# A change to a kernel

A Trainium2 kernel in Tile. Each change is traced through the code before it is run; then its result is given, and at the end why.

## The inputs

From the reference program:

~~~python
kernel_name = 'mk_perceiver_d2_seqx_r4_71cb23'
~~~

The reference program's inputs, by name, type and shape:

~~~text
x: float32 [2, 256, 256]
ctx_512: float32 [2, 4096, 128]
L0_xattn_Wq: float32 [256, 256]
L0_xattn_Wkv: float32 [512, 128]
L0_xattn_Wo: float32 [256, 256]
L0_attn_conv_w: float32 [256, 1, 4]
L0_attn_conv_b: float32 [256]
L0_attn_A: float32 [256, 16]
L0_attn_Bp_w: float32 [16, 256]
L0_attn_Bp_b: float32 [16]
L0_attn_Cp_w: float32 [16, 256]
L0_attn_Cp_b: float32 [16]
L0_attn_D: float32 [256]
L0_attn_gate_w: float32 [256, 256]
L0_attn_gate_b: float32 [256]
L0_attn_out_w: float32 [256, 256]
L0_attn_out_b: float32 [256]
L0_attn_ln_g: float32 [256]
L0_attn_ln_b: float32 [256]
L0_ffn_w_freq_real: float32 [256, 256]
L0_ffn_w_freq_imag: float32 [256, 256]
L0_ffn_bias: float32 [256]
L1_xattn_Wq: float32 [256, 256]
L1_xattn_bq: float32 [256]
L1_xattn_Wk: float32 [128, 256]
L1_xattn_bk: float32 [256]
L1_xattn_Wv: float32 [128, 256]
L1_xattn_bv: float32 [256]
L1_attn_wq: float32 [256, 256]
L1_attn_bq: float32 [256]
L1_attn_wk: float32 [256, 256]
L1_attn_bk: float32 [256]
L1_attn_wv: float32 [256, 256]
L1_attn_bv: float32 [256]
L1_attn_wo: float32 [256, 256]
L1_attn_bo: float32 [256]
L1_ffn_W1: float32 [8, 1024, 256]
L1_ffn_W2: float32 [8, 256, 1024]
L1_ffn_Wr: float32 [8, 256]
~~~

## The kernel

This version passes the check below. Parts that the changes do not touch are left out, as marked.

~~~python
import math
from contextlib import ExitStack
from itertools import chain
import concourse.bass as bass
import concourse.tile as tile
from concourse import mybir
from concourse.masks import make_identity
F32 = mybir.dt.float32
AF = mybir.ActivationFunctionType
ALU = mybir.AluOpType
AX = mybir.AxisListType
P = 128
B, NQ, D = 2, 256, 256
NT = B * NQ // P
NC, CD = 4096, 128
H, DH = 16, 16
NG = 4
VW = DH + 1
NS = 16
E, FF = 8, 1024
NF = FF // P
TOP_Q = min(NQ, max(1, int(math.log(NQ))))
TOP_E = 2
EPS = 1e-5
BOUND = 1e30
LOWEST = -3.0e38
# ... lines 27 to 45 left out
def layers(ctx: ExitStack, tc: tile.TileContext, d: dict, out: bass.AP, general: bool):
    nc = tc.nc
    pool = lambda name, bufs: tc.tile_pool(name=name, bufs=bufs)
    const = ctx.enter_context(pool("const", 1))
    acts = ctx.enter_context(pool("acts", 1))
    small = ctx.enter_context(pool("small", 4))
    big = ctx.enter_context(pool("big", 1))
# ... lines 53 to 57 left out
    def bank(name):
        return ps1.tile([P, 512], F32, tag="bank", name=name)
    def sums_bank(name):
        return psa.tile([P, 512], F32, tag="av", name=name)
    def large(tag, name):
        return big.tile([P, 4096], F32, tag=tag, name=name)
    def banks(name):
        return ps2.tile([P, 2, 512], F32, tag="banks", name=name)
    ident = const.tile([P, P], F32, tag="ident", name="ident")
# ... lines 67 to 69 left out
    def load(name, shape, src, eng=None):
# ... lines 71 to 78 left out
    ctxT = [large(f"ctx{b}", f"ctxT{b}") for b in range(B)]
# ... lines 80 to 102 left out
    wo0, bcw, gate_w, out_w, x1_wq, x1_wkT, x1_wv, a1_wq, a1_wk, a1_wv, a1_wo, wr = (
        const.tile([P, d[n].shape[0] // P, d[n].shape[1]], F32, tag=n, name=n)
# ... lines 105 to 109 left out
    bcb = const.tile([P, 2 * NS], F32, tag="l0_bcb", name="l0_bcb")
    nrow = d["rows"].shape[0]
    rows = const.tile([P, nrow, D], F32, tag="rows", name="rows")
    a1_qb = const.tile([P, NG], F32, tag="a1_qb", name="a1_qb")
    a1_kb = const.tile([P, NG], F32, tag="a1_kb", name="a1_kb")
    def late(t, *src):
        def load(behind):
            nc.gpsimd.tensor_copy(t[:, 0, :1] if len(t.shape) == 3 else t[:, :1], behind)
# ... lines 118 to 120 left out
    def ctxT1(c):
        o = ctxT[1][:, c * NC // 4 : (c + 1) * NC // 4]
        return late(o, (o, d["ctxT"][1, :, c * NC // 4 : (c + 1) * NC // 4]))
    LATE = [ctxT1(c) for c in range(4)] + [
        late(t, (t, d[n].rearrange("(c p) n -> p c n", p=P)))
        for t, n in (
            (wo0, "l0_wo"), (bcw, "l0_bcw"), (gate_w, "l0_gate_w"), (out_w, "l0_out_w"), (cols, "cols"),
            (x1_wq, "x1_wq"), (x1_wkT, "x1_wkT"), (x1_wv, "x1_wv"), (a1_wq, "a1_wq"), (a1_wk, "a1_wk"),
            (a1_wv, "a1_wv"), (a1_wo, "a1_wo"), (wr, "moe_wr"),
        )
    ] + [
        late(bcb, (bcb, d["l0_bcb"].rearrange("n o -> (n o)").partition_broadcast(P))),
        late(
            rows,
            (rows, d["rows"].rearrange("r e -> (r e)").partition_broadcast(P).rearrange("p (r e) -> p r e", r=nrow)),
        ),
        late(a1_qb, (a1_qb, d["a1_qb"]), (a1_kb, d["a1_kb"])),
    ]
    OUT_B, LN_G, LN_B, FFN_B, X1_BV, A1_BV, A1_BO = range(7)
    CONV_W, CONV_B, SKIP, GATE_B, X1_BQ, X1_BK, LOG_A = 0, 4, 5, 6, 7, 8, 9
    in_order = [False]
    class Engine:
        def __init__(self, engine):
            self.engine = engine
        def __getattr__(self, name):
            def call(*args, **kw):
# ... lines 147 to 153 stand in the diff
        ve.tensor_scalar_add(r, mv[:, :, 1], EPS)
        ve.reciprocal(r, r)
        yield
        se.activation(r, r, AF.Sqrt)
        yield
        return r
    def rstd_by_vector(mv):
        n = mv.shape[1]
        v = small.tile([P, n], F32, tag="rstd", name="var")
        r = small.tile([P, n], F32, tag="rstd", name="rstd")
        t = small.tile([P, n], F32, tag="rstd", name="rt")
        ve.tensor_scalar_add(v, mv[:, :, 1], EPS)
        i32 = mybir.dt.int32
        ve.tensor_scalar(r.bitcast(i32), v.bitcast(i32), -0.5, float(0x5F3759DF), ALU.mult, ALU.add)
        yield
        for _ in range(4):
            ve.scalar_tensor_tensor(t, r, -0.5, r, ALU.mult, ALU.mult)
            ve.tensor_mul(t, t, v)
            ve.scalar_tensor_tensor(r, t, 1.5, r, ALU.add, ALU.mult)
            yield
        return r
    def normalised(src, dst, rstd_of=rstd_of):
        n = src.shape[1]
        st = small.tile([P, n, 6], F32, tag="bnst", name="bnst")
        mv = small.tile([P, n, 2], F32, tag="bnmv", name="bnmv")
# ... lines 179 to 182 left out
        r = yield from rstd_of(mv)
        for t in range(n):
            ve.tensor_scalar(
                dst[:, t, :], src[:, t, :], mv[:, t, 0:1], r[:, t : t + 1], ALU.subtract, ALU.mult
            )
            yield
    def turned(src, dst, ps):
        for c in range(2):
            for t in range(2):
                te.transpose(
# ... lines 193 to 197 left out
    XN = lambda b: acts.tile([P, 2, D], F32, tag=f"xn{b}", name=f"xn{b}")
    XNT = lambda b: acts.tile([P, 2, NQ], F32, tag=f"xnT{b}", name=f"xnT{b}")
    def of(b):
        return x[:, 2 * b : 2 * b + 2, :]
# ... lines 202 to 204 left out
    def project_rows(ps, src, t, w):
        for c in range(2):
            te.matmul(
                ps, lhsT=src[:, c, t * P : (t + 1) * P], rhs=w[:, c, :], start=(c == 0), stop=(c == 1)
            )
    def lowest_of(m, negm):
        for qt in range(2):
            ve.tensor_scalar_mul(negm[:, qt, :, 0], m(qt), -1.0)
    def lower(q, negm, ps):
        for qt in range(2):
            te.transpose(
                ps[:, qt * P : (qt + 1) * P], negm[:, qt, :, :].rearrange("p j r -> p (j r)"), ident
            )
        yield
        ve.tensor_tensor(q, q, ps[:, :NQ], ALU.add)
        yield
    def add_rows(b, src, w, bank):
        srcT = XNT(b)
        yield from turned(src, srcT, bank("ps_tr"))
        ps = bank("ps_wo")
        for t in range(2):
            project_rows(ps[:, t * D : (t + 1) * D], srcT, t, w)
            yield HOLD
        ve.tensor_tensor(of(b), of(b), ps.rearrange("p (t e) -> p t e", t=2), ALU.add)
        yield
# ... lines 230 to 237 left out
    above = route.tile([P, P], F32, tag="above", name="above")
    ones = route.tile([P, P], F32, tag="ones", name="ones")
# ... lines 240 to 246 left out
    def route_constants(zeros):
# ... lines 248 to 252 left out
        for t, step, base in ((first_slot, P, 0), (rank, -1, E), (further, 1, 0), (beyond, ROOM, P)):
            nc.gpsimd.iota(
                t, pattern=[[step, t.shape[1]]], base=base, channel_multiplier=0, allow_small_or_imprecise_dtypes=True
# ... lines 256 to 261 left out
    sp, U, STATE = {}, {}, {}
# ... lines 263 to 290 left out
        ps = bank("ps_wqT")
# ... lines 292 to 299 left out
        ps = bank("ps_maps")
# ... lines 301 to 320 left out
    def state_prologue(b, bank):
        yield from add_rows(b, O[b], wo0, bank)
        xn = XN(b)
        yield from normalised(of(b), xn, rstd_of if b else rstd_by_vector)
        xnT = XNT(b)
# ... lines 326 to 328 left out
        part = lambda i, c: main[:, i * 512 : (i + 1) * 512].rearrange("p (c n) -> p c n", c=c)
# ... lines 330 to 333 left out
        if b:
            more = STATE["more"][:, 1536:]
# ... lines 336 to 388 left out
        ps = bank("ps_ut")
# ... lines 390 to 493 left out
    def state_epilogue(b, bank):
# ... lines 495 to 497 left out
        ve.tensor_tensor(a["xn"], a["xn"], rows[:, OUT_B, :].unsqueeze(1).to_broadcast([P, 2, D]), ALU.add)
        yield
        y = a["ub"][0]
        ps = bank("ps_y0")
# ... lines 502 to 507 left out
        for c in range(2):
            ve.scalar_tensor_tensor(
                y[:, c, :], a["u"][:, c, :], cols[:, c, SKIP : SKIP + 1], ps[:, c * NQ : (c + 1) * NQ],
                ALU.mult, ALU.add,
# ... lines 512 to 515 left out
        st = small.tile([P, 2, 6], F32, tag="bnst", name="bnst")
        mv = small.tile([P, 2, 2], F32, tag="bnmv", name="bnmv")
        ps = bank("ps_z")
        for t in range(2):
            project_rows(ps[:, t * D : (t + 1) * D], y, t, out_w)
            yield HOLD
        zs = [a["xn"][:, t, :] for t in range(2)]
        for t in range(2):
            ve.tensor_tensor(zs[t], zs[t], ps[:, t * D : (t + 1) * D], ALU.add)
# ... lines 525 to 529 left out
        r = yield from (rstd_of if b else rstd_by_vector)(mv)
        zg = a["ub"][1]
        for t in range(2):
            ve.scalar_tensor_tensor(
                zg[:, t, :], zs[t], mv[:, t, 0:1], rows[:, LN_G, :], ALU.subtract, ALU.mult
            )
            ve.scalar_tensor_tensor(
                x[:, 2 * b + t, :], zg[:, t, :], r[:, t : t + 1], x[:, 2 * b + t, :], ALU.mult, ALU.add
            )
            yield
    def spectral_layer(b, bank):
        xn = XN(b)
        yield from normalised(of(b), xn)
        xnT = XNT(b)
        yield from turned(xn, xnT, bank("ps_tr"))
        ve.tensor_tensor(of(b), of(b), rows[:, FFN_B, :].unsqueeze(1).to_broadcast([P, 2, D]), ALU.add)
        yield
        ps = bank("ps_s")
        for t in range(2):
            project_rows(ps[:, t * D : (t + 1) * D], xnT, t, spectral)
# ... lines 550 to 560 stand in the diff
        yield from turned(xn, xnT, bank("ps_tr"))
        qk = XN(b)[:, 0, :]
        ps = bank("ps_qk")
        for c in range(2):
            te.matmul(ps[:, :NQ], lhsT=qk_w[:, c, :], rhs=xnT[:, c, :], start=(c == 0), stop=(c == 1))
        yield
        ve.tensor_scalar(qk, ps[:, :NQ], qk_b[:, :1], None, ALU.add)
        yield
        qb = small.tile([P, 2], F32, tag="qb", name="qb")
        ps = bank("ps_qb")
        for t in range(2):
            for c in range(2):
                te.matmul(
                    ps[:, t : t + 1], lhsT=xnT[:, c, t * P : (t + 1) * P], rhs=qk_b[:, 1 + c : 2 + c],
                    start=(c == 0), stop=(c == 1),
                )
# ... lines 577 to 585 stand in the diff
            mp = small.tile([P, NC // 512], F32, tag="mp1", name="mp1")
            for c in range(NC // 512):
                ps = bank("ps_s1")
                s = slice(c * 512, (c + 1) * 512)
                te.matmul(ps, lhsT=qk[:, t * P : (t + 1) * P], rhs=ctxT[b][:, s], start=True, stop=True)
                yield
                ve.tensor_scalar(p[:, s], ps, 1.0, None, ALU.mult, ALU.max, accum_out=mp[:, c : c + 1])
                yield
                if c % 2 and exps:
                    exps.pop(0)()
                    yield
            m = small.tile([P, 1], F32, tag="m1", name="m1")
            ve.reduce_max(m, mp, axis=AX.X)
            ve.tensor_add(m, m, qb[:, t : t + 1])
            nb = small.tile([P, 1], F32, tag="nb", name="nb")
            ve.tensor_sub(nb, qb[:, t : t + 1], m)
            parts = small.tile([P, 4], F32, tag="rsp", name="rsp")
            for c in range(4):
                s = slice(c * NC // 4, (c + 1) * NC // 4)
                exps.append(
                    lambda s=s, c=c: se.activation(p[:, s], p[:, s], AF.Exp, bias=nb, accum_out=parts[:, c : c + 1])
                )
            return parts
        parts = []
        for t in range(2):
            parts.append((yield from scores(t)))
        while exps:
            exps.pop(0)()
            yield
        for t in range(2):
# ... lines 616 to 623 stand in the diff
        def weigh(k2, pT):
            for c in range(2):
                k = 2 * k2 + c
                te.matmul(
                    av[:, :NQ], lhsT=nat[b][:, k, :], rhs=pT[:, c, :], start=(k == 0), stop=(k == NC // P - 1)
                )
        for k2 in range(NC // P // 2):
            ps = bank("ps_pt")
            for c in range(2):
                k = (2 * k2 + c) * P
                for t in range(2):
                    te.transpose(ps[:, (2 * c + t) * P : (2 * c + t + 1) * P], pr[t][:, k : k + P], ident)
            yield
            at = b * 1536 + k2 % 2 * 512
            pT = STATE["more"][:, at : at + 512].rearrange("p (c q) -> p c q", c=2)
            if k2 % 2:
                se.copy(pT, ps.rearrange("p (c q) -> p c q", c=2))
            else:
                ve.tensor_copy(pT, ps.rearrange("p (c q) -> p c q", c=2))
            yield
            if waiting:
                weigh(*waiting)
            waiting = (k2, pT)
            yield
        weigh(*waiting)
        yield
# ... lines 650 to 685 stand in the diff
            project(ps[:, :NQ], a1_wq, gs, xnT)
            project(ps[:, NQ:], a1_wk, gs, xnT)
            yield
# ... lines 689 to 834 stand in the diff
    qk = large("Q", "qk")
    QT = [qk[:, g * NT * P : (g + 1) * NT * P] for g in range(NG)]
    KCS = [qk[:, (NG + i) * 512 : (NG + i + 1) * 512] for i in range(4)]
    head = large("V1", "head")
    if not general:
        KCS = [head[:, 2048 + i * 512 : 2048 + (i + 1) * 512] for i in range(4)] + KCS
    XNS = {}
    def normal(b):
        if b:
            xn, xnT = XN(1), XNT(0)
        else:
            xn = head[:, : 2 * D].rearrange("p (t e) -> p t e", t=2)
            xnT = head[:, 2 * D : 4 * D].rearrange("p (c n) -> p c n", c=2)
        XNS[b] = xnT
        for _ in normalised(of(b), xn, rstd_by_vector if b else rstd_of):
            yield
        ps = bank("ps_tr")
        for c in range(2):
            for t in range(2):
                te.transpose(ps[:, c * NQ + t * P : c * NQ + (t + 1) * P], xn[:, t, c * P : (c + 1) * P], ident)
        if not b:
            yield
        ve.tensor_copy(xnT.rearrange("p c n -> p (c n)"), ps)
        yield
    def queries(g, b):
        ps = bank("ps_q")
        project(ps[:, :NQ], wq0, slice(g * P, (g + 1) * P), XNS[b])
        ve.tensor_scalar_mul(QT[g][:, b * NQ : (b + 1) * NQ], ps[:, :NQ], DH**-0.5)
    groups = [(b, g) for b in range(B) for g in range(NG)]
    NK = NC // P
    STEPS = NK // 2
    HW = 8 * VW
    chunks = NC // 512
    SEEN = P
    VT, KC, AV = {}, {}, {}
    KB = [large(f"K{i}", f"KB{i}") for i in range(3)]
    wkc = one.tile([P, H * DH], F32, tag="wkc", name="wkc")
    def blank(i, first=0):
# ... lines 873 to 875 left out
    def keys(h2, c, copy, n=1):
        b, half = divmod(h2, 2)
        ps = bank("ps_k") if n == 1 else banks("ps_k")
# ... lines 879 to 888 left out
    def place(G, c):
        kc = KC[G // 2, c]
        for j in range(4):
            at = 64 * (G % 2) + 16 * j
# ... lines 893 to 895 left out
    def values_of(h2, k4, copy, n=1):
        b, half = divmod(h2, 2)
        if k4 == 0:
            vt = big.tile([P, NK * HW + 16], F32, tag=f"V{half}", name="V")
# ... lines 900 to 902 left out
        ps = bank("ps_v") if n == 1 else banks("ps_v")
# ... lines 904 to 944 left out
        for _ in lower(QT[g][:, b * NQ : (b + 1) * NQ], negm, bank("ps_negm")):
# ... lines 946 to 963 left out
    def weigh(n, p):
        G, kp = divmod(n, STEPS)
        b, g = groups[G]
        vt = VT[2 * b + g // 2]
        if kp == 0:
            AV[G] = sums_bank("av")
        for c in range(2):
            for j in range(4):
                at = (2 * kp + c) * HW + (4 * (g % 2) + j) * VW
                te.matmul(
                    AV[G][32 * j : 32 * j + 32, :NQ],
                    lhsT=vt[:, at : at + 32],
                    rhs=p[:, j, c * NQ : (c + 1) * NQ],
                    start=(kp == 0 and c == 0),
                    stop=(kp == STEPS - 1 and c == 1),
                )
        if kp == STEPS - 1:
            av = AV[G]
            AV[G] = XNT(1)[:, 0, :] if G % 2 else one.tile([P, NQ], F32, tag="av", name="av")
            ve.tensor_copy(AV[G], av[:, :NQ])
    def finished(G):
        b, g = groups[G]
        ps = bank("ps_o")
        for qt in range(2):
            te.transpose(ps[:, qt * P : (qt + 1) * P], AV[G][:, qt * P : (qt + 1) * P], ident)
        o = ps[:, : 2 * P].rearrange("p (q j r) -> p q j r", q=2, r=32)[:, :, :, :VW]
        if not general:
            two = XN(1)[:, :, : 8 * VW].rearrange("p i (q j r) -> p i q j r", q=2, r=VW)
            whole, o, same = o, two[:, 0], two[:, 1]
            ve.tensor_scalar(o, whole, BOUND, -BOUND, ALU.min, ALU.max)
            ve.tensor_tensor(same, o, whole, ALU.is_equal)
            ve.tensor_reduce(bounded[:, G : G + 1], same, axis=AX.XYZ, op=ALU.min)
        f = small.tile([P, 2, 4], F32, tag="af", name="f")
        ve.reciprocal(f, o[:, :, :, DH])
        ve.tensor_tensor(
            O[b][:, :, 4 * DH * g : 4 * DH * (g + 1)].rearrange("p q (j r) -> p q j r", r=DH),
            o[:, :, :, :DH],
            f.unsqueeze(3).to_broadcast([P, 2, 4, DH]),
            ALU.mult,
        )
# ... lines 1004 to 1010 stand in the diff
    def run(steps):
        for _ in steps:
            pass
    def compact_keys():
        se.copy(
            wkc.rearrange("p (h r) -> p h r", r=DH),
            wk0[:, 0, :].rearrange("p (h r) -> p h r", r=32)[:, :, 1 : 1 + DH],
        )
    def first_keys():
        ps = banks("ps_k")
        for c in range(2):
            te.matmul(
                ps[:, c, :], lhsT=wk0[:, 0, :P], rhs=ctxT[0][:, c * 512 : (c + 1) * 512], start=True, stop=True
            )
        se.activation(KB[0][:, :1024], ps.rearrange("p c n -> p (c n)"), AF.Identity, bias=one0)
    blank(0, 1024)
    if general:
        for f in LATE:
            f(x[:, 0, :1])
        route_constants(O[1][:, 0, :])
# ... lines 1031 to 1034 left out
        for b in range(B):
            run(normal(b))
            for g in range(NG):
                queries(g, b)
        for G in range(len(groups)):
            if G % 2 == 0:
# ... lines 1041 to 1045 left out
                for k4 in range(NK // 4):
                    values_of(G // 2, k4, ve.tensor_copy)
# ... lines 1048 to 1054 left out
    else:
# ... lines 1056 to 1081 left out
        ps = sums_bank("ps_warm")
        for _ in range(8):
# ... lines 1084 to 1086 left out
        for _ in range(4):
# ... lines 1088 to 1090 left out
        for _ in range(3):
# ... lines 1092 to 1100 left out
        keys(0, 0, se.copy, 2)
        nxt = greatest(0)
        next(nxt)
        values_of(0, 2, se.copy, 2)
        run(nxt)
        other = normal(1)
        for n in range(NM):
# ... lines 1108 to 1113 left out
            if n:
                weigh(n - 1, P_OF(n - 1))
            if n in behind:
                behind[n]()
            if n >= 68 and i not in (3, 9, 11):
                states_on()
            if n >= 20:
                next(other, None)
            if i == 3 and G:
                finished(G - 1)
            if i == 9 and G + 1 < len(groups):
                nxt = greatest(G + 1)
            if i >= 9 and G + 1 < len(groups):
                next(nxt, None)
                if i == 11:
                    run(nxt)
        weigh(NM - 1, P_OF(NM - 1))
        finished(len(groups) - 1)
        for _ in states:
            pass
        in_order[0] = False
    first_banks.close()
# ... lines 1136 to 1141 stand in the diff
    HOMES = ("ctx0", "ctx1", "Q", "K0", "K2", "K1", "V1")
    halves, weights = [], {}
    def home():
        w = large(HOMES[len(halves) // 2], "w")
        halves.extend((w[:, : 2 * FF], w[:, 2 * FF :]))
    def load_half(k, j, i, e, at):
        src = d[("moe_w1", "moe_w2")[i]]
        src = src[e] if isinstance(e, int) else src[bass.ds(e, 1)].rearrange("o k f -> (o k) f")
        w = halves[at].rearrange("p (c f) -> p c f", c=NF if i else 2)
        nc.sync.dma_start(out=w, in_=src.rearrange("(c p) f -> p c f", p=P))
        weights[k, j, i] = w, at
    LOADED = len(HOMES)
    xn5 = const.tile([P, NT, D], F32, tag="l0_wq", name="xn5")
    count = const.tile([P, P], F32, tag="l0_wv", name="count")
    nc.gpsimd.iota(count, pattern=[[1, P]], base=1, channel_multiplier=0, allow_small_or_imprecise_dtypes=True)
    logits = const.tile([P, NT, E], F32, tag="logits", name="logits")
    def router(b, bank):
        yield from normalised(of(b), xn5[:, 2 * b : 2 * b + 2, :])
        xnT = XNT(b)
        yield from turned(xn5[:, 2 * b : 2 * b + 2, :], xnT, bank("ps_tr"))
        ps = bank("ps_r")
        for t in range(2):
            project_rows(ps[:, t * E : (t + 1) * E], xnT, t, wr)
        yield
        ve.tensor_copy(logits[:, 2 * b : 2 * b + 2, :], ps[:, : 2 * E].rearrange("p (t e) -> p t e", e=E))
        yield
    def later(*what):
# ... lines 1169 to 1183 stand in the diff
    in_order[0] = True
    for which in "" if general else ORDER:
        next(streams[which], None)
    for which in "mba":
        for _ in streams[which]:
# ... lines 1189 to 1195 stand in the diff
            load_half(e, 0, i, e, 2 * e + i)
    in_order[0] = False
    with pool("ffn", 1) as one:
        gathered = large("P", "gathered")
        room = big.tile([P, 4368], F32, tag="V0", name="room")
        warm = small.tile([P, 1], F32, tag="warm", name="warm")
        nc.scalar.activation(warm, xn5[:, NT - 1, :1], AF.Exp, scale=0.0)
        picked = one.tile([P, NT + 1, E], F32, tag="picked", name="picked")
        nc.vector.memset(picked[:, NT, :], 0.0)
        def at_work(n):
            ps = bank("ps_work")
            for _ in range(n):
                te.matmul(ps[:, :D], lhsT=ident, rhs=rows[:, LN_G, :], start=True, stop=True)
        over_t = lambda t: t.unsqueeze(1).to_broadcast([P, NT, E])
        over_e = lambda t: t.unsqueeze(2).to_broadcast([P, NT, E])
        lg = logits
        best = one.tile([P, TOP_E, NT], F32, tag="best", name="best")
        sel = one.tile([P, TOP_E, NT, E], F32, tag="sel", name="sel")
        rest = one.tile([P, NT, E], F32, tag="rest", name="rest")
        f = one.tile([P, NT], F32, tag="fr", name="fr")
        for i in range(TOP_E):
            of_these = rest if i else lg
            nc.vector.reduce_max(best[:, i, :], of_these, axis=AX.X)
            nc.vector.tensor_tensor(sel[:, i, :, :], of_these, over_e(best[:, i, :]), ALU.is_equal)
            nc.vector.tensor_tensor(sel[:, i, :, :], sel[:, i, :, :], over_t(rank), ALU.mult)
            nc.vector.reduce_max(f, sel[:, i, :, :], axis=AX.X)
            nc.vector.tensor_tensor(sel[:, i, :, :], over_t(rank), over_e(f), ALU.is_equal)
            if i + 1 < TOP_E:
                nc.vector.scalar_tensor_tensor(rest, sel[:, i, :, :], LOWEST, lg, ALU.mult, ALU.add)
        nc.vector.tensor_add(picked[:, :NT, :], sel[:, 0, :, :], sel[:, 1, :, :])
        in_order[0] = True
        at_work(4)
        ps = bank("ps_n")
        te.matmul(
            ps[:, : (NT + 1) * E], lhsT=above, rhs=picked.rearrange("p t e -> p (t e)"), start=True, stop=False
        )
        for t in range(NT):
            te.matmul(
# ... lines 1234 to 1243 left out
        number = one.tile([P, NT, E], F32, tag="number", name="number")
        nc.vector.scalar_tensor_tensor(number, pos, 1.0, picked[:, :NT, :], ALU.add, ALU.mult)
        def direct(k):
            S = gathered[:, 2048 + k * 512 : 2048 + (k + 1) * 512].rearrange("p (t n) -> p t n", t=NT)
# ... lines 1248 to 1259 left out
        more = one.tile([P, E], F32, tag="more", name="more")
# ... lines 1261 to 1264 left out
        nc.vector.reduce_sum(more, over, axis=AX.X)
# ... lines 1266 to 1271 left out
        slot = one.tile([P, NT, E], F32, tag="slot", name="slot")
# ... lines 1273 to 1277 left out
        both = one.tile([P, TOP_E, NT], F32, tag="both", name="both")
        nc.vector.reduce_sum(both, two, axis=AX.X)
        at = one.tile([P, TOP_E, NT], mybir.dt.int32, tag="at", name="at")
# ... lines 1281 to 1293 left out
        before = one.tile([P, PARTS, E], F32, tag="before", name="before")
# ... lines 1295 to 1301 left out
        nc.vector.reduce_sum(who, before, axis=AX.X)
# ... lines 1303 to 1324 left out
        nc.vector.reduce_sum(sm, pe, axis=AX.X)
# ... lines 1326 to 1338 left out
        def turn(k):
# ... lines 1340 to 1372 left out
        def gather_parts(k):
            room_of(k)
            for i in range(2):
# ... lines 1376 to 1378 left out
                copy = nc.scalar.copy if i else nc.vector.tensor_copy
# ... lines 1380 to 1423 left out
        def collect(i, t):
            row = gathered[:, (i * NT + t) * D : (i * NT + t + 1) * D]
# ... lines 1426 to 1435 left out
        def blocks(k0, k1, used, turned=lambda k: None):
# ... lines 1437 to 1458 left out
        def next_weights(k, i):
            for j in range(1 if k < E else PART):
                if wanted:
                    block, part, which, e = wanted.pop(0)
# ... lines 1463 to 1506 left out
def _laid_out(i):
# ... lines 1508 to 1526 left out
    return {
# ... lines 1528 to 1535 left out
        "cols": np.concatenate(
# ... lines 1537 to 1543 left out
            axis=1,
# ... lines 1545 to 1590 left out
~~~

## The check

Each version is built for the chip and then run in the instruction-level simulator with its race detector on. The run must end, and the outputs must be finite and agree with the reference within bounds. A version can fail by a data race, a semaphore race, a deadlock, NaN or inf, wrong values, a read of memory that it has not written, or a refusal by the build. The simulator fills memory that was never written with NaN and refuses most reads of bytes that still belong to an earlier tile. Tile gives a tile its slot at its first write; tiles of one tag take their slots in the order in which the code first writes them, while other ready work may be reordered; a deadlock over slots is found when the kernel is built.

## Change 1, to the kernel above

~~~diff
--- before.py
+++ after.py
@@ -147,7 +147,7 @@
                 i = getattr(self.engine, name)(*args, **kw)
                 return tc.keep_in_program_order(i) if in_order[0] else i
             return call
-    te, ve, se = Engine(nc.tensor), Engine(nc.vector), Engine(nc.scalar)
+    te, ve, se, ge = (Engine(e) for e in (nc.tensor, nc.vector, nc.scalar, nc.gpsimd))
     def rstd_of(mv):
         n = mv.shape[1]
         r = small.tile([P, n], F32, tag="rstd", name="rstd")
@@ -550,11 +550,11 @@
             yield
         ve.tensor_tensor(of(b), of(b), ps.rearrange("p (t e) -> p t e", t=2), ALU.add)
         yield
-    nat, X1 = {}, {}
+    nat = {}
     def context_rows(b):
         nat[b] = large("K0" if b else "Q", f"nat{b}").rearrange("p (k c) -> p k c", c=CD)
         nc.sync.dma_start(out=nat[b], in_=d["ctx"][b].rearrange("(k p) c -> p k c", p=P))
-    def context_scores(b, bank):
+    def context_queries(b, bank):
         xn = XN(b)
         yield from normalised(of(b), xn)
         xnT = XNT(b)
@@ -577,9 +577,25 @@
         yield
         ve.tensor_scalar(qb, ps[:, :2], qk_b[:, 3:4], None, ALU.add)
         yield
+        return qk, qb
+    def context_out(b, oT, rec, bank):
+        ps = bank("ps_o1")
+        for t in range(2):
+            te.matmul(
+                ps[:, t * D : (t + 1) * D], lhsT=oT[:, t * P : (t + 1) * P], rhs=x1_wv[:, 0, :],
+                start=True, stop=True,
+            )
+        yield
+        for t in range(2):
+            ve.scalar_tensor_tensor(
+                x[:, 2 * b + t, :], ps[:, t * D : (t + 1) * D], rec[:, t : t + 1], x[:, 2 * b + t, :],
+                ALU.mult, ALU.add,
+            )
+        yield
+    def exact_context(b, bank):
+        qk, qb = yield from context_queries(b, bank)
         pr = [large(tag, "pr") for tag in (("V0", "P") if b else ("K1", "V1"))]
         rec = small.tile([P, 2], F32, tag="rec", name="rec")
-        X1[b] = pr, rec
         exps = []
         def scores(t):
             p = pr[t]
@@ -616,8 +632,6 @@
             ve.reduce_sum(rec[:, t : t + 1], parts[t], axis=AX.X)
         ve.reciprocal(rec, rec)
         yield
-    def context_sums(b, bank):
-        pr, rec = X1[b]
         ve.tensor_tensor(of(b), of(b), rows[:, X1_BV, :].unsqueeze(1).to_broadcast([P, 2, D]), ALU.add)
         av = bank("av1")
         waiting = None
@@ -650,36 +664,145 @@
         oT = XNT(b)[:, 0, :]
         ve.tensor_copy(oT, av[:, :NQ])
         yield
-        ps = bank("ps_o1")
+        yield from context_out(b, oT, rec, bank)
+    def context_layer(b, bank):
+        qk, qb = yield from context_queries(b, bank)
+        ve.tensor_tensor(of(b), of(b), rows[:, X1_BV, :].unsqueeze(1).to_broadcast([P, 2, D]), ALU.add)
+        m = small.tile([P, 2], F32, tag="mx1", name="mx1")
+        ps = bank("ps_first")
         for t in range(2):
             te.matmul(
-                ps[:, t * D : (t + 1) * D], lhsT=oT[:, t * P : (t + 1) * P], rhs=x1_wv[:, 0, :],
-                start=True, stop=True,
+                ps[:, t * P : (t + 1) * P], lhsT=qk[:, t * P : (t + 1) * P], rhs=ctxT[b][:, :P], start=True, stop=True
             )
         yield
-        for t in range(2):
-            ve.scalar_tensor_tensor(
-                x[:, 2 * b + t, :], ps[:, t * D : (t + 1) * D], rec[:, t : t + 1], x[:, 2 * b + t, :],
-                ALU.mult, ALU.add,
+        ve.reduce_max(m, ps[:, : 2 * P].rearrange("p (t k) -> p t k", t=2), axis=AX.X)
+        ve.tensor_tensor(m, m, qb, ALU.add)
+        ve.tensor_sub(m, qb, m)
+        ve.tensor_scalar_mul(m, m, 1.0 / 32)
+        turn = XN(b)[:, 1, :]
+        ve.tensor_tensor(
+            turn.rearrange("p (t k) -> p t k", t=2), ident.unsqueeze(1).to_broadcast([P, 2, P]),
+            m.unsqueeze(2).to_broadcast([P, 2, P]), ALU.mult,
+        )
+        yield
+        ps = bank("ps_row")
+        te.matmul(ps[:, :NQ], lhsT=ones, rhs=turn, start=True, stop=True)
+        yield
+        row = XNT(b)[:, 1, :]
+        se.copy(row, ps[:, :NQ])
+        yield
+        room = STATE["more"][:, 1536:] if b else large("K1", "weights")
+        pT = [room[:, 512 * i : 512 * (i + 1)].rearrange("p (c q) -> p c q", c=2) for i in range(4)]
+        total = room[:, 2048:2560].rearrange("p (c q) -> p c q", c=2)
+        av = bank("av1")
+        waiting = []
+        def weigh(k2):
+            for c in range(2):
+                k = 2 * k2 + c
+                te.matmul(
+                    av[:, :NQ], lhsT=nat[b][:, k, :], rhs=pT[k2 % 4][:, c, :], start=(k == 0), stop=(k == NC // P - 1)
+                )
+        for k4 in range(NC // P // 8):
+            some = [bank("ps_s1") for _ in range(4)]
+            for j in range(4):
+                r = slice(32 * j, 32 * j + 32)
+                te.matmul(
+                    some[j], lhsT=ones[r, :], rhs=row[r, :].unsqueeze(1).to_broadcast([32, 2, NQ]),
+                    start=True, stop=False,
+                )
+            yield
+            for j in range(4):
+                k2 = 4 * k4 + j
+                for c in range(2):
+                    k = (2 * k2 + c) * P
+                    te.matmul(
+                        some[j][:, c * NQ : (c + 1) * NQ], lhsT=ctxT[b][:, k : k + P], rhs=qk, start=False, stop=True
+                    )
+                yield
+                p = pT[k2 % 4]
+                se.activation(p, some[j].rearrange("p (c q) -> p c q", c=2), AF.Exp)
+                if k2 == 1:
+                    ge.tensor_tensor(total, pT[0], p, ALU.add)
+                elif k2:
+                    ge.tensor_tensor(total, total, p, ALU.add)
+                waiting.append(k2)
+                yield
+                if len(waiting) == 2:
+                    weigh(waiting.pop(0))
+                    yield
+        weigh(waiting.pop(0))
+        yield
+        ps = bank("ps_total")
+        for t in range(2):
+            for c in range(2):
+                te.matmul(
+                    ps[:, t : t + 1], lhsT=total[:, c, t * P : (t + 1) * P], rhs=ones[:, :1], start=(c == 0), stop=(c == 1)
+                )
+        yield
+        oT, same = XNT(b)[:, 0, :], XNT(b)[:, 1, :]
+        ve.tensor_scalar(oT, av[:, :NQ], BOUND, -BOUND, ALU.min, ALU.max)
+        ve.tensor_tensor(same, oT, av[:, :NQ], ALU.is_equal)
+        ve.tensor_reduce(bounded[:, len(groups) + 2 * b : len(groups) + 2 * b + 1], same, axis=AX.X, op=ALU.min)
+        yield
+        rec = small.tile([P, 2], F32, tag="rec", name="rec")
+        whole = small.tile([P, 2], F32, tag="whole", name="whole")
+        ve.tensor_scalar_min(rec, ps[:, :2], BOUND)
+        ve.tensor_tensor(whole, rec, ps[:, :2], ALU.is_equal)
+        ve.tensor_reduce(bounded[:, len(groups) + 2 * b + 1 : len(groups) + 2 * b + 2], whole, axis=AX.X, op=ALU.min)
+        ve.reciprocal(rec, rec)
+        yield
+        yield from context_out(b, oT, rec, bank)
+    PICK = {}
+    def picking(pool):
+        expand = pool.tile([H, P], F32, tag="expand", name="expand")
+        e = expand.rearrange("p (g n) -> p g n", g=NG)
+        nc.gpsimd.memset(expand, 1.0)
+        for sign, base in ((1, 0), (-1, TOP_Q - 1)):
+            nc.gpsimd.affine_select(
+                out=e, in_=e, pattern=[[sign * 4 * TOP_Q, NG], [sign, 32]], compare_op=ALU.is_ge, fill=0.0,
+                base=base, channel_multiplier=-sign * TOP_Q,
             )
-        yield
+        nc.gpsimd.memset(e[:, :, 4 * TOP_Q :], 0.0)
+        own = pool.tile([P, 32], F32, tag="own", name="own")
+        nc.gpsimd.memset(own, 0.0)
+        for j in range(4):
+            nc.gpsimd.memset(own[32 * j : 32 * j + 32, TOP_Q * j : TOP_Q * (j + 1)], DH**-0.5)
+        theirs = pool.tile([P, 2, P], F32, tag="theirs", name="theirs")
+        nc.gpsimd.memset(theirs, 0.0)
+        for c in range(2):
+            t = theirs[:, c, :].rearrange("p (g n) -> p g n", g=NG)[:, :, : 4 * TOP_Q]
+            t = t.rearrange("p g (j u) -> p g j u", u=TOP_Q)
+            nc.gpsimd.memset(t, 1.0)
+            for sign, base in ((1, P * c), (-1, DH - 1 - P * c)):
+                nc.gpsimd.affine_select(
+                    out=t, in_=t, pattern=[[-sign * 4 * DH, NG], [-sign * DH, 4], [0, TOP_Q]],
+                    compare_op=ALU.is_ge, fill=0.0, base=base, channel_multiplier=sign,
+                )
+        which = pool.tile([1, P], F32, tag="which", name="which")
+        w = which.rearrange("p (g n) -> p g n", g=NG)
+        nc.gpsimd.memset(which, -1.0)
+        for u in range(TOP_Q):
+            nc.gpsimd.memset(w[:, :, u : 4 * TOP_Q : TOP_Q], float(u + 1))
+        nth = pool.tile([P, 1], F32, tag="nth", name="nth")
+        PICK.update(expand=expand, own=own, theirs=theirs, which=which, nth=nth)
     def self_attention(b, bank):
         xn = XN(b)
         yield from normalised(of(b), xn)
         xnT = XNT(b)
         yield from turned(xn, xnT, bank("ps_tr"))
-        exps = large("P" if b else "K1", "aexps")
         rest = big.tile([P, 4368], F32, tag="V0" if b else "V1", name="arest")
-        QT = [rest[:, g * NQ : (g + 1) * NQ] for g in range(NG)]
-        KT = [rest[:, (NG + g) * NQ : (NG + g + 1) * NQ] for g in range(NG)]
-        sums = [rest[:, (2 * NG + g) * NQ : (2 * NG + g + 1) * NQ] for g in range(NG)]
-        at = 3 * NG * NQ
-        nv = H * VW
-        vt = rest[:, at : at + 2 * (nv + 16)].rearrange("p (k r) -> p k r", k=2)
-        at += 2 * (nv + 16)
-        m = rest[:, at : at + 256].rearrange("p (q h) -> p q h", q=2)
-        neg = rest[:, at + 256 : at + 512].rearrange("p (q j r) -> p q j r", q=2, j=4)
-        nc.gpsimd.memset(rest[:, at : at + 512], 0.0)
+        used = [0]
+        def part(*shape):
+            n = math.prod(shape)
+            t = rest[:, used[0] : used[0] + n]
+            used[0] += n
+            return t.rearrange("p (a n) -> p a n", a=shape[0]) if len(shape) == 2 else t
+        QT, KT = ([part(NQ) for _ in range(NG)] for _ in range(2))
+        v, m = part(2, D), part(2, H)
+        mt, left, number = part(NQ + 8), part(NQ + 8), part(NQ)
+        picked, S, XT = part(NQ), part(2, P), part(2, P)
+        ve.tensor_tensor(of(b), of(b), rows[:, A1_BO, :].unsqueeze(1).to_broadcast([P, 2, D]), ALU.add)
+        yield
         for g in range(NG):
             gs = slice(g * P, (g + 1) * P)
             ps = bank("ps_aqk")
@@ -689,146 +812,129 @@
             ve.tensor_scalar(QT[g], ps[:, :NQ], a1_qb[:, g : g + 1], DH**-0.5, ALU.add, ALU.mult)
             se.activation(KT[g], ps[:, NQ:], AF.Identity, bias=a1_kb[:, g : g + 1])
             yield
-        heads = vt[:, :, :nv].rearrange("p k (h r) -> p k h r", r=VW)
-        nc.gpsimd.memset(vt[:, :, nv:], 0.0)
-        nc.gpsimd.memset(heads[:, :, :, DH], 1.0)
-        ps = bank("ps_av")
-        for t in range(2):
-            project_rows(ps[:, t * D : (t + 1) * D], xnT, t, a1_wv)
-        yield
-        for t in range(2):
-            ve.tensor_tensor(
-                heads[:, t, :, :DH],
-                ps[:, t * D : (t + 1) * D].rearrange("p (h r) -> p h r", r=DH),
-                rows[:, A1_BV, :].rearrange("p (h r) -> p h r", r=DH),
-                ALU.add,
-            )
-        yield
-        def first(g, j0):
-            ps = [bank("ps_am") for _ in range(2)]
-            def half(qt):
-                for jj in range(2):
-                    r = slice(32 * (j0 + jj), 32 * (j0 + jj) + 32)
+            ps = [bank("ps_am") for _ in range(4)]
+            for qt in range(2):
+                for j in range(4):
+                    r = slice(32 * j, 32 * j + 32)
                     te.matmul(
-                        ps[jj][:, qt * NQ : (qt + 1) * NQ], lhsT=QT[g][r, qt * P : (qt + 1) * P], rhs=KT[g][r, :],
+                        ps[j][:, qt * NQ : (qt + 1) * NQ], lhsT=QT[g][r, qt * P : (qt + 1) * P], rhs=KT[g][r, :],
                         start=True, stop=True,
                     )
-            def done():
-                for jj in range(2):
-                    ve.reduce_max(
-                        m[:, :, 4 * g + j0 + jj], ps[jj].rearrange("p (q k) -> p q k", q=2), axis=AX.X
-                    )
-                    yield
-            return half, done
-        def second(g, j0, p):
-            sc = [bank("asc") for _ in range(2)]
-            def half(kc):
-                for jj in range(2):
-                    r = slice(32 * (j0 + jj), 32 * (j0 + jj) + 32)
-                    te.matmul(
-                        sc[jj][:, kc * NQ : (kc + 1) * NQ], lhsT=KT[g][r, kc * P : (kc + 1) * P], rhs=QT[g][r, :],
-                        start=True, stop=True,
-                    )
-            def done():
-                for jj in range(2):
-                    se.activation(p[:, j0 + jj, :], sc[jj], AF.Exp)
-                    yield
-            return half, done
-        def weigh(g, p):
-            av = bank("aav")
-            for kc in range(2):
-                for j in range(4):
-                    te.matmul(
-                        av[32 * j : 32 * j + 32, :NQ],
-                        lhsT=vt[:, kc, (4 * g + j) * VW : (4 * g + j) * VW + 32],
-                        rhs=p[:, j, kc * NQ : (kc + 1) * NQ],
-                        start=(kc == 0),
-                        stop=(kc == 1),
-                    )
-            yield
-            ve.tensor_copy(sums[g], av[:, :NQ])
-            yield
-        pe = lambda g: exps[:, g % 2 * 2048 : (g % 2 + 1) * 2048].rearrange("p (j n) -> p j n", j=4)
-        mask = small.tile([P, 2, H], F32, tag="mask", name="mask")
-        o_all = acts.tile([P, 2, D], F32, tag=f"O{b}", name="aO")
-        tail = small.tile([H, 8], F32, tag="lowest", name="lowest")
-        nc.gpsimd.memset(tail, LOWEST)
-        def choice():
-            mt = rest[:H, NG * NQ : NG * NQ + NQ + 8]
-            ve.tensor_copy(mt[:, NQ:], tail)
-            ps = bank("ps_mt")
-            for qt in range(2):
-                te.transpose(ps[:, qt * P : (qt + 1) * P], m[:, qt, :], ident)
-            yield
-            ve.tensor_copy(mt[:, :NQ], ps[:H, :NQ])
-            yield
-            top = small.tile([H, 8], F32, tag="top", name="top")
-            ve.max(top, mt)
-            ve.memset(top[:, TOP_Q:], LOWEST)
-            left = rest[:H, : NQ + 8]
-            ve.match_replace(left, top, mt, -LOWEST)
-            ve.tensor_tensor(left, left, mt, ALU.not_equal)
-            yield
-            ps = bank("ps_mk")
-            for qt in range(2):
-                te.transpose(ps[:, qt * H : (qt + 1) * H], left[:, qt * P : (qt + 1) * P], ident[:H, :H])
-            yield
-            ve.tensor_copy(mask, ps[:, : 2 * H].rearrange("p (q h) -> p q h", q=2))
-            yield
-        def chosen(g):
-            ps = bank("ps_ao")
-            for qt in range(2):
-                te.transpose(ps[:, qt * P : (qt + 1) * P], sums[g][:, qt * P : (qt + 1) * P], ident)
-            yield
-            o = ps[:, : 2 * P].rearrange("p (q j r) -> p q j r", q=2, r=32)
-            f = small.tile([P, 2, 4], F32, tag="af", name="af")
-            ve.reciprocal(f, o[:, :, :, DH])
-            ve.tensor_mul(f, f, mask[:, :, 4 * g : 4 * g + 4])
-            ve.tensor_tensor(
-                o_all[:, :, 4 * DH * g : 4 * DH * (g + 1)].rearrange("p q (j r) -> p q j r", r=DH),
-                o[:, :, :, :DH],
-                f.unsqueeze(3).to_broadcast([P, 2, 4, DH]),
-                ALU.mult,
-            )
-        choosing = choice()
-        for n in range(NG + 3):
-            one_pass, other = n < NG, 0 <= n - 2 < NG
-            for jm, js in ((2, 0), (0, 2)):
-                a = first(n, jm) if one_pass else None
-                w = second(n - 2, js, pe(n - 2)) if other else None
-                for half in range(2):
-                    if a:
-                        a[0](half)
-                    if w:
-                        w[0](half)
-                if a or w:
-                    yield
-                if w:
-                    yield from w[1]()
-                if a:
-                    yield from a[1]()
-                if jm == 2 and 0 <= n - 1 < NG:
-                    yield from lower(QT[n - 1], neg, bank("ps_negm"))
-                for _ in range(2 if n >= NG else 0):
-                    yield next(choosing, None)
-            if one_pass:
-                lowest_of(lambda qt: m[:, qt, 4 * n : 4 * n + 4], neg)
-                yield
-            if 0 <= n - 3:
-                yield from weigh(n - 3, pe(n - 3))
-            if n == NG:
-                ve.tensor_tensor(of(b), of(b), rows[:, A1_BO, :].unsqueeze(1).to_broadcast([P, 2, D]), ALU.add)
-                yield
-            if n == NG + 1:
-                yield from chosen(0)
-                yield
-            if n == NG + 2:
-                for g in range(1, NG):
-                    yield from chosen(g)
-                    yield
-        for _ in choosing:
-            yield
-        yield from add_rows(b, o_all, a1_wo, bank)
+            yield
+            for j in range(4):
+                ve.reduce_max(m[:, :, 4 * g + j], ps[j].rearrange("p (q k) -> p q k", q=2), axis=AX.X)
+                yield
+            if g == 0:
+                ps = bank("ps_av")
+                for t in range(2):
+                    project_rows(ps[:, t * D : (t + 1) * D], xnT, t, a1_wv)
+                yield
+                ve.tensor_tensor(
+                    v, ps.rearrange("p (t e) -> p t e", t=2), rows[:, A1_BV, :].unsqueeze(1).to_broadcast([P, 2, D]),
+                    ALU.add,
+                )
+                yield
+            if g == 1 and b == 0:
+                ps = bank("ps_nth")
+                te.matmul(ps[:, :1], lhsT=PICK["which"], rhs=ones[:1, :1], start=True, stop=True)
+                yield
+                ve.tensor_copy(PICK["nth"], ps[:, :1])
+                yield
+        ve.memset(mt[:H, NQ:], LOWEST)
+        ps = bank("ps_mt")
+        for qt in range(2):
+            te.transpose(ps[:H, qt * P : (qt + 1) * P], m[:, qt, :], ident)
+        yield
+        ve.tensor_copy(mt[:H, :NQ], ps[:H, :NQ])
+        yield
+        top = small.tile([H, 8], F32, tag="top", name="top")
+        ve.max(top, mt[:H])
+        ve.memset(top[:, TOP_Q:], LOWEST)
+        ve.match_replace(left[:H], top, mt[:H], -LOWEST)
+        ve.tensor_tensor(left[:H], left[:H], mt[:H], ALU.not_equal)
+        yield
+        ve.tensor_tensor_scan(
+            number[:H], ones[:H, :1].to_broadcast([H, NQ]), left[:H, :NQ], 0.0, ALU.mult, ALU.add
+        )
+        ve.tensor_mul(number[:H], number[:H], left[:H, :NQ])
+        yield
+        ps = bank("ps_st")
+        te.matmul(ps[:, :NQ], lhsT=PICK["expand"], rhs=number[:H], start=True, stop=True)
+        yield
+        ve.tensor_scalar(picked, ps[:, :NQ], PICK["nth"], None, ALU.is_equal)
+        yield
+        ps = bank("ps_s")
+        for t in range(2):
+            te.transpose(ps[:, t * P : (t + 1) * P], picked[:, t * P : (t + 1) * P], ident)
+        yield
+        ve.tensor_copy(S.rearrange("p t n -> p (t n)"), ps[:, : 2 * P])
+        yield
+        ps = bank("ps_xs")
+        for c in range(2):
+            for t in range(2):
+                te.matmul(
+                    ps[:, c * P : (c + 1) * P], lhsT=xn[:, t, c * P : (c + 1) * P], rhs=S[:, t, :],
+                    start=(t == 0), stop=(t == 1),
+                )
+        yield
+        ve.tensor_copy(XT.rearrange("p c n -> p (c n)"), ps[:, : 2 * P])
+        yield
+        ps = bank("ps_qs")
+        for g in range(NG):
+            for c in range(2):
+                te.matmul(
+                    ps[:, 32 * g : 32 * g + 32], lhsT=a1_wq[:, c, g * P : (g + 1) * P], rhs=XT[:, c, 32 * g : 32 * g + 32],
+                    start=(c == 0), stop=(c == 1),
+                )
+        yield
+        QS = S[:, 0, :].rearrange("p (g n) -> p g n", g=NG)
+        ve.tensor_tensor(
+            QS, ps[:, :P].rearrange("p (g n) -> p g n", g=NG), a1_qb.unsqueeze(2).to_broadcast([P, NG, 32]), ALU.add
+        )
+        ve.tensor_tensor(QS, QS, PICK["own"].unsqueeze(1).to_broadcast([P, NG, 32]), ALU.mult)
+        yield
+        ps = bank("ps_sc")
+        for g in range(NG):
+            te.matmul(ps[32 * g : 32 * g + 32, :NQ], lhsT=QS[:, g, :], rhs=KT[g], start=True, stop=True)
+        yield
+        least = small.tile([P, 1], F32, tag="m1", name="least")
+        ve.reduce_max(least, ps[:, :NQ], axis=AX.X)
+        ve.tensor_scalar_mul(least, least, -1.0)
+        yield
+        e = XT.rearrange("p c n -> p (c n)")
+        total = small.tile([P, 1], F32, tag="nb", name="total")
+        se.activation(e, ps[:, :NQ], AF.Exp, bias=least, accum_out=total)
+        yield
+        ve.reciprocal(total, total)
+        ps = bank("ps_et")
+        for t in range(2):
+            te.transpose(ps[:, t * P : (t + 1) * P], e[:, t * P : (t + 1) * P], ident)
+        yield
+        ve.tensor_copy(S.rearrange("p t n -> p (t n)"), ps[:, : 2 * P])
+        yield
+        ps = bank("ps_ob")
+        for c in range(2):
+            for t in range(2):
+                te.matmul(
+                    ps[:, c * P : (c + 1) * P], lhsT=v[:, t, c * P : (c + 1) * P], rhs=S[:, t, :],
+                    start=(t == 0), stop=(t == 1),
+                )
+        yield
+        ve.tensor_tensor(XT, ps[:, : 2 * P].rearrange("p (c n) -> p c n", c=2), PICK["theirs"], ALU.mult)
+        yield
+        ps = bank("ps_ow")
+        for c in range(2):
+            te.matmul(ps[:, :D], lhsT=XT[:, c, :], rhs=a1_wo[:, c, :], start=(c == 0), stop=(c == 1))
+        yield
+        OW = QT[0]
+        se.mul(OW, ps[:, :D], total)
+        yield
+        ps = bank("ps_wo")
+        for t in range(2):
+            te.matmul(ps[:, t * D : (t + 1) * D], lhsT=picked[:, t * P : (t + 1) * P], rhs=OW, start=True, stop=True)
+        yield
+        ve.tensor_tensor(of(b), of(b), ps.rearrange("p (t e) -> p t e", t=2), ALU.add)
+        yield
     O = [acts.tile([P, 2, D], F32, tag=f"O{b}", name=f"O{b}") for b in range(B)]
     layer0 = ExitStack()
     one = layer0.enter_context(pool("l0x", 1))
@@ -1004,7 +1110,7 @@
     NM = STEPS * len(groups)
     exps = large("P", "exps")
     P_OF = lambda n: exps[:, n % 2 * 2048 : (n % 2 + 1) * 2048].rearrange("p (j n) -> p j n", j=4)
-    bounded = const.tile([P, len(groups)], F32, tag="bounded", name="bounded")
+    bounded = const.tile([P, len(groups) + 2 * B], F32, tag="bounded", name="bounded")
     made = {}
     def at(n, *what):
         made.setdefault(n, []).append(what)
@@ -1136,6 +1242,9 @@
     ctxT[0] = large("ctx0", "ctxT0")
     nc.sync.dma_start(out=ctxT[0], in_=d["ctxT"][0])
     STATE["more"] = large("K2", "more")
+    layer0.close()
+    picks = ExitStack()
+    picking(picks.enter_context(pool("picks", 1)))
     post = ctx.enter_context(tc.tile_pool(name="post", bufs=8, space=bass.MemoryType.PSUM))
     def bank(name):
         return post.tile([P, 512], F32, tag="s", name=name)
@@ -1169,15 +1278,14 @@
         for f, *at in what:
             f(*at)
         yield
+    context = exact_context if general else context_layer
     streams = {
         "a": chain(
             state_prologue(1, bank), state_loop(1, bank, 1), state_epilogue(1, bank),
-            spectral_layer(1, bank), later((context_rows, 1)), context_scores(1, bank),
-            context_sums(1, bank), self_attention(1, bank), router(1, bank),
+            spectral_layer(1, bank), later((context_rows, 1)), context(1, bank), self_attention(1, bank), router(1, bank),
         ),
         "b": chain(
-            spectral_layer(0, bank), later((context_rows, 0)), context_scores(0, bank), context_sums(0, bank),
-            self_attention(0, bank), router(0, bank),
+            spectral_layer(0, bank), later((context_rows, 0)), context(0, bank), self_attention(0, bank), router(0, bank),
         ),
         "m": spectral_matrix(bank),
     }
@@ -1189,7 +1297,7 @@
             pass
     for stream in streams.values():
         assert next(stream, stream) is stream
-    layer0.close()
+    picks.close()
     for e in range(LOADED):
         home()
         for i in range(2):
~~~

### Trace

1. The diff, hunk by hunk.
   - `ge` is added as an `Engine` over `nc.gpsimd`.
   - `context_scores` becomes `context_queries`, which returns `qk, qb`. `X1` goes.
   - `context_out` is split off: one bank, `oT`, `rec`, `x1_wv`, `x`. `exact_context` is the old scores and sums joined.
   - `context_layer` is new: tiles of tags `xn{b}`, `xnT{b}`, `K1` or `STATE["more"]`, `mx1`, `rec`, `whole`; banks `ps_first`, `ps_row`, `av1`, four `ps_s1`, `ps_total`; columns of `bounded`.
   - `picking` is new: five constants in a pool `picks`.
   - `self_attention` is rewritten on one tile `arest`, with up to four `ps_am` banks at once.
   - `bounded` grows from 8 to 12 columns.
   - `layer0.close()` moves up before `picks`, and `picks.close()` stands in its old place.
   - The streams call `context(b, bank)`, which is `context_layer` unless `general`.

2. `ge` operands. `ge.tensor_tensor(total, pT[0], p, ALU.add)` has three SBUF operands, and no PSUM one, so the ban on GpSimd touching PSUM is not met. For k2=0 nothing is added; k2=1 writes `total` from `pT[0]` and `pT[1]`; k2=2 reads a written `total`; k2=15 is the last. `total` is columns 2048:2560 of `room`; for b=1 `room` has 4096-1536 = 2560 columns, so it ends exactly at the tile's end. Closes.

3. `picking` by numbers. TOP_Q = int(ln 256) = 5. `expand` keeps 20g+n between 5h and 5h+4, so h=4g+j takes n=5j..5j+4; n from 20 to 31 is then zeroed. `which` is -1 outside n<20 and u+1 inside. `theirs` keeps p+128c between 16(4g+j) and 16(4g+j)+15. These agree with sixteen heads of width 16. Each constant is written before its use in `self_attention`, except `nth`, which is written at g==1 of b==0. Whether that precedes b=1's read in code order depends on `ORDER`, whose definition is not printed.

4. `self_attention` space. QT and KT take 2048 columns, `v` 512, `m` 32, `mt` and `left` 528, `number` and `picked` 512, `S` and `XT` 512: 4144 of 4368. `XT` is reused as `e` and `S` as `QS` inside one tile, so those are ordinary dependencies, each after the earlier reader in code order. Unused columns get zero scores and `picked` zero, because 0 is not -1. Closes.

5. `context_layer` shift arithmetic. `m` becomes qb-(max+qb), then is divided by 32. `ones` times `turn` puts m[q]/32 in every row of `row`, and a 32-row contraction restores m[q]. The four K=32 matmuls lie on separate row tiles and write four separate banks, which meets the Trainium skill's PSUM page: two row tiles must not write one bank together. On the chip, the K=128 matmuls then add without `start`. Closes numerically.

6. Bank count. `av1` plus four `some` is five of the eight `post` slots. The other stream can ask for four `ps_am` or another five. Question: can one stream's first matmul wait on a bank whose drain lies later on TensorE in the kept program order? With `in_order[0] = True` it could, but the interleaving is in `ORDER`, which is not printed. Left open.

7. The `xn{b}` tag in `context_layer`. The printed factory is `XN = lambda b: acts.tile([P, 2, D], F32, tag=f"xn{b}", name=f"xn{b}")`, and `acts` is `pool("acts", 1)`, so the tag has one slot and each `XN(b)` call makes a new tile.
   - First tile: `xn = XN(b)` in `context_queries`, last read by `turned(xn, xnT, ...)`. It is finished before the next is written.
   - Second tile: `qk = XN(b)[:, 0, :]`, written by `ve.tensor_scalar(qk, ps[:, :NQ], qk_b[:, :1], None, ALU.add)` and returned.
   - Third tile: `turn = XN(b)[:, 1, :]`, written by `ve.tensor_tensor(turn.rearrange(...), ident..., m..., ALU.mult)`.
   The slice `[:, 1, :]` reads as if it were the other half of `qk`'s tile. Is it? No; it is half 1 of a fresh tile, which needs the same slot.

8. Is `qk` finished when `turn` is first written? `ps_first` reads `qk` before that. The loop reads it again: `te.matmul(some[j][:, c * NQ : (c + 1) * NQ], lhsT=ctxT[b][:, k : k + P], rhs=qk, start=False, stop=True)`, from k4=0, j=0, k=0 to k4=3, j=3, k=31·128. So the tile of `qk` is released only after the 32nd of these matmuls.

9. Can those matmuls run before `turn` has its slot? They add to `some[j]`, first written with `rhs=row[r, :]...`. `row` is `se.copy(row, ps[:, :NQ])`, whose source is `te.matmul(ps[:, :NQ], lhsT=ones, rhs=turn, ...)`. The chain is: write of `turn` waits for release of `qk`; release of `qk` waits for the loop matmuls; they wait for `row`, `row` for `ps_row`, `ps_row` for `turn`. This is a data cycle, so no reordering of ready work opens it, and the TensorE order kept by `in_order` points the same way. It holds for b=0 and b=1 and does not depend on `ORDER`.

10. The same shape at the end: `oT, same = XNT(b)[:, 0, :], XNT(b)[:, 1, :]` makes two tiles of `xnT{b}`, also one slot. `oT` is written, then `same` is written by the `is_equal`, while `context_out` reads `oT` later as `lhsT`. `same` must wait for `oT`'s release, whose last reader feeds from `rec`. On VectorE, in kept program order, `ve.reciprocal(rec, rec)` and the reads through `ps_o1` come after `same`; the TensorE reader of `oT` need not wait for `same`. If the matmuls of `context_out` run, `oT` is released by them, so a cycle here must come from another link. One is looked for: those matmuls need only `oT`, `x1_wv`, a bank and TensorE order, none printed as depending on `same`. So this second place, unlike step 7, is not shown to block.

11. Remaining places. `bounded` now has four columns written only in the streams; its reader is not printed. `ones` was read only late before, and where the non-general path calls `route_constants` is not printed. `layer0.close()` now precedes the streams; whether unprinted stream code still uses its tiles cannot be seen. `exact_context` makes no second `XN(b)` tile while `qk` lives, so the general path avoids step 9; the ordinary path builds `context_layer`.

12. Weighing. The cycle over the single `xn{b}` slot is certain on every schedule and lies in printed lines. A slot deadlock is found when the kernel is built, so it comes before any effect in steps 6 or 11 that would show only in the simulator. The forecast is a deadlock: the first write of `turn` waits for a `qk` whose last readers wait for `turn`.

Verdict before the run: it deadlocks (chance of passing: 4 in 100).

### Result

The version deadlocked.

~~~text
DeadlockException: Deadlock detected!
Tile w_5422 (needed by I-5423, InstDMACopy from kernel.py::1260) is waiting for a slot of tag 'ctx1' of pool 'big' (bufs=1); all of that tag's slots are held by ctxT1_85.
Tile w_5419 (needed by I-5420, InstDMACopy from kernel.py::1260) is waiting for a slot of tag 'ctx0' of pool 'big' (bufs=1); all of that tag's slots are held by ctxT0_4083.
Tile w_5425 (needed by I-5426, InstDMACopy from kernel.py::1260) is waiting for a slot of tag 'Q' of pool 'big' (bufs=1); all of that tag's slots are held by nat0_4337.
Tile w_5431 (needed by I-5432, InstDMACopy from kernel.py::1260) is waiting for a slot of tag 'K2' of pool 'big' (bufs=1); all of that tag's slots are held by more_4085.
Tile w_5428 (needed by I-5429, InstDMACopy from kernel.py::1260) is waiting for a slot of tag 'K0' of pool 'big' (bufs=1); all of that tag's slots are held by nat1_4839.
Tile xn0_4470 (needed by I-4471, InstTensorTensor from kernel.py::147) is waiting for a slot of tag 'xn0' (without tag= or offset=, a tile's tag is its name) of pool 'acts' (bufs=1); all of that tag's slots are held by xn0_4407.
If the tiles on a line above must be live at the same time, raise bufs= for their tag or give some of them another tag.
  line 1695, in kernel: with tile.TileContext(nc) as tc:
~~~

## Why change 1 failed

Another version passed the same check. Against the failing version (the hunks that bear on the fault; 2 others are left out):

~~~diff
--- before.py
+++ after.py
@@ -559,7 +559,8 @@
         yield from normalised(of(b), xn)
         xnT = XNT(b)
         yield from turned(xn, xnT, bank("ps_tr"))
-        qk = XN(b)[:, 0, :]
+        both = XN(b)
+        qk = both[:, 0, :]
         ps = bank("ps_qk")
         for c in range(2):
             te.matmul(ps[:, :NQ], lhsT=qk_w[:, c, :], rhs=xnT[:, c, :], start=(c == 0), stop=(c == 1))
@@ -577,7 +578,7 @@
         yield
         ve.tensor_scalar(qb, ps[:, :2], qk_b[:, 3:4], None, ALU.add)
         yield
-        return qk, qb
+        return qk, both[:, 1, :], qb
     def context_out(b, oT, rec, bank):
         ps = bank("ps_o1")
         for t in range(2):
@@ -666,7 +667,7 @@
         yield
         yield from context_out(b, oT, rec, bank)
     def context_layer(b, bank):
-        qk, qb = yield from context_queries(b, bank)
+        qk, turn, qb = yield from context_queries(b, bank)
         ve.tensor_tensor(of(b), of(b), rows[:, X1_BV, :].unsqueeze(1).to_broadcast([P, 2, D]), ALU.add)
         m = small.tile([P, 2], F32, tag="mx1", name="mx1")
         ps = bank("ps_first")
@@ -679,7 +680,6 @@
         ve.tensor_tensor(m, m, qb, ALU.add)
         ve.tensor_sub(m, qb, m)
         ve.tensor_scalar_mul(m, m, 1.0 / 32)
-        turn = XN(b)[:, 1, :]
         ve.tensor_tensor(
             turn.rearrange("p (t k) -> p t k", t=2), ident.unsqueeze(1).to_broadcast([P, 2, P]),
             m.unsqueeze(2).to_broadcast([P, 2, P]), ALU.mult,
@@ -688,7 +688,8 @@
         ps = bank("ps_row")
         te.matmul(ps[:, :NQ], lhsT=ones, rhs=turn, start=True, stop=True)
         yield
-        row = XNT(b)[:, 1, :]
+        left = XNT(b)
+        oT, row = (left[:, i, :] for i in range(2))
         se.copy(row, ps[:, :NQ])
         yield
         room = STATE["more"][:, 1536:] if b else large("K1", "weights")
@@ -739,7 +740,7 @@
                     ps[:, t : t + 1], lhsT=total[:, c, t * P : (t + 1) * P], rhs=ones[:, :1], start=(c == 0), stop=(c == 1)
                 )
         yield
-        oT, same = XNT(b)[:, 0, :], XNT(b)[:, 1, :]
+        same = row
         ve.tensor_scalar(oT, av[:, :NQ], BOUND, -BOUND, ALU.min, ALU.max)
         ve.tensor_tensor(same, oT, av[:, :NQ], ALU.is_equal)
         ve.tensor_reduce(bounded[:, len(groups) + 2 * b : len(groups) + 2 * b + 1], same, axis=AX.X, op=ALU.min)
~~~

The rule is in the message: all slots of tag `xn0` in pool `acts` (bufs=1) are held by `xn0_4407`, and `xn0_4470`, needed by an `InstTensorTensor`, waits.

The code gives the pair. `XN` makes a new tile at each call. In `context_queries`, `qk = XN(b)[:, 0, :]` takes the slot. In `context_layer`, `turn = XN(b)[:, 1, :]` is half 1 of another tile, whose first write is the `ve.tensor_tensor(turn.rearrange(...` line.

That write needs `qk`'s tile released. Its last readers are the loop's matmuls with `rhs=qk`. They add onto banks started from `row`; `row` is copied from `ps_row`, and `ps_row` is a matmul with `rhs=turn`. The cycle therefore lies in the data itself, so no order of ready work breaks it. That `xn0_4407` is `qk`'s tile is inferred, since every such tile has that name.

The `w` lines follow from this: those `big` slots belong to tiles whose layers cannot finish.

The cure is `both = XN(b)`, returning `both[:, 1, :]`, unpacking it as `turn`, and dropping the `XN(b)` call in `context_layer`. One tile then holds both halves, and the write of `turn` waits for no slot.

On a chip. The build stops while the instructions are being ordered, so no program exists and nothing reaches a chip.

The trace in hindsight. Step 9, on steps 7 and 8, decided it and gives the real cycle.

Step 10 is false: "this second place, unlike step 7, is not shown to block". The first write of `same`, `ve.tensor_tensor(same, oT, av[:, :NQ], ALU.is_equal)`, itself reads `oT`. It waits for the slot of `xnT{b}`, which cannot be freed before that same instruction has run: a certain second deadlock by the printed code, not run alone. The passing version lacks it, since `oT` and `row` are halves of one tile and `same = row`.

Step 10's "whose last reader feeds from `rec`" is also false: the `oT` matmul reads `oT` and `x1_wv`.

Steps 3, 6 and 11 left doubts on unprinted lines; the deadlock settles none of them.

To carry over. When a change calls a tile factory again for "the other half" of a tag with bufs=1, check that every reader of the earlier tile can run before the new tile's first write. Include the operands of the writing instruction itself.
